# A change to a kernel

A Trainium2 kernel in raw Bass. Each change is traced through the code before it is run; then its result is given, and at the end why.

## The inputs

From the reference program:

~~~python
kernel_name = 'mk_decoder_postln_d2_seqx_r8_7ba2c5'
~~~

The reference program's inputs, by name, type and shape:

~~~text
x: float32 [4, 256, 128]
ctx_512: float32 [4, 1601, 64]
L0_attn_Wq: float32 [128, 128]
L0_attn_bq: float32 [128]
L0_attn_Wk: float32 [128, 128]
L0_attn_bk: float32 [128]
L0_attn_Wv: float32 [128, 128]
L0_attn_bv: float32 [128]
L0_attn_Wo: float32 [128, 128]
L0_attn_bo: float32 [128]
L0_xattn_Wk: float32 [128, 128]
L0_xattn_bk: float32 [128]
L0_xattn_Wq: float32 [128, 128]
L0_xattn_bq: float32 [128]
L0_xattn_Wv: float32 [128, 128]
L0_xattn_bv: float32 [128]
L0_xattn_Wck: float32 [64, 128]
L0_xattn_bck: float32 [128]
L0_xattn_Wcq: float32 [128, 128]
L0_xattn_bcq: float32 [128]
L0_xattn_Wcv: float32 [64, 128]
L0_xattn_bcv: float32 [128]
L0_xattn_Wp: float32 [128, 128]
L0_xattn_bp: float32 [128]
L0_ffn_Wg: float32 [8, 128]
L0_ffn_W1: float32 [8, 256, 128]
L0_ffn_b1: float32 [8, 256]
L0_ffn_W2: float32 [8, 256, 128]
L0_ffn_b2: float32 [8, 256]
L0_ffn_W3: float32 [8, 128, 256]
L0_ffn_b3: float32 [8, 128]
L1_attn_w_in: float32 [128, 256]
L1_attn_b_in: float32 [256]
L1_attn_w_gx: float32 [8, 32, 16]
L1_attn_b_gx: float32 [128]
L1_attn_w_ga: float32 [8, 32, 16]
L1_attn_b_ga: float32 [128]
L1_attn_a_real_param: float32 [128]
L1_attn_a_imag_param: float32 [128]
L1_attn_w_out: float32 [256, 128]
L1_attn_b_out: float32 [128]
L1_xattn_Wq: float32 [128, 128]
L1_xattn_bq: float32 [128]
L1_xattn_Wk: float32 [64, 128]
L1_xattn_bk: float32 [128]
L1_xattn_Wv: float32 [64, 128]
L1_xattn_bv: float32 [128]
L1_ffn_w1_w: float32 [512, 128]
L1_ffn_w1_s: float32 [512]
L1_ffn_w2_w: float32 [512, 128]
L1_ffn_w2_s: float32 [512]
L1_ffn_h1_w: float32 [512, 512]
L1_ffn_h1_s: float32 [512]
L1_ffn_h2_w: float32 [512, 512]
L1_ffn_h2_s: float32 [512]
L1_ffn_w3_w: float32 [128, 512]
L1_ffn_w3_s: float32 [128]
~~~

## The kernel

This version passes the check below. Parts that the changes do not touch are left out, as marked.

~~~python
from contextlib import ExitStack
import numpy as np
import concourse.bass as bass
from concourse import mybir
ALU = mybir.AluOpType
ACT = mybir.ActivationFunctionType
AX = mybir.AxisListType
F32 = mybir.dt.float32
BF16 = mybir.dt.bfloat16
F32R = mybir.dt.float32r
U32 = mybir.dt.uint32
NB, TQ, C = 4, 256, 128
T = NB * TQ
H, HD = 16, 8
TK, CC = 1601, 64
NKT = (TK + 127) // 128
KLAST = TK - 128 * (NKT - 1)
NG = H // 4
NU = NB * NG
NST = NKT + 2
ROWS = 6 * HD
KROWS = ROWS + 2
GROUP = 64
VW = HD + 1
E, DFF = 8, 256
HID = 512
CH = 512
NCH = T // CH
# ... lines 29 to 34 stand in the diff
HALVES, TURN = 15, -1
P_RING, S2_RING = 4, 3
S1_LEAD = 7
MASKED = -1e30
EXP_LN = "natural_log_exp_and_others"
# ... lines 40 to 42 left out
def columns_of(tensor, widths):
    at, views = 0, []
    for w in widths:
        views.append(tensor[:, at:at + w])
        at += w
# ... lines 48 to 58 left out
def decoder_program(nc, a, out):
    persistent = ExitStack()
    with persistent:
        def keep(name, shape, dt=F32):
            return persistent.enter_context(nc.sbuf_tensor(name, shape, dt))
# ... lines 64 to 66 left out
        def sems(stack, *names):
            made = [sem_owner[0].enter_context(nc.semaphore(n)) for n in names]
            if sem_owner[0] is first_sems:
                first_named.extend(made)
            return made
        X = keep("X", [C, T])
        R = keep("R", [C, T])
        base = keep("base", [128, a["base"].shape[1]])
# ... lines 75 to 82 stand in the diff
        def ln_parts(stack, tag, psum_c, psum_v, r_ready, apart=False, buffers=None):
            sq, lnv, rstd = buffers or [stack.enter_context(nc.sbuf_tensor(f"{tag}_{n}", [C, T], F32)) for n in ("sq", "ln", "rstd")]
            centred, squared, var_ready, lnv_ready, rstd_ready, x_ready = sems(
                stack, *[f"{tag}_{n}" for n in ("centred", "squared", "var", "lnv", "rstd", "x")])
# ... lines 87 to 117 left out
        def slot(name, shape, dt):
            return slots_scope.enter_context(nc.sbuf_tensor(name, shape, dt))
        kc = [slot(f"kc{s}", [128, 2, TK], BF16) for s in range(SLOTS)]
        ks = [slot(f"ks{s}", [128, 2, TQ], BF16) for s in range(SLOTS)]
        qq = [slot(f"qq{s}", [128, 2, 2, TQ], BF16) for s in range(SLOTS)]
# ... lines 123 to 126 left out
        def held(scope, name, shape, dt=F32):
            return scope.enter_context(nc.sbuf_tensor(name, shape, dt))
# ... lines 129 to 131 left out
        with ExitStack() as x_scope:
            xk = held(x_scope, "xk", [C, 3, T], BF16)
            xq = held(x_scope, "xq", [C, 3, 2, T], BF16)
# ... lines 135 to 148 left out
        with ExitStack() as st:
            prob = held(st, "prob", [128, P_RING, 4, TQ])
            with ExitStack() as parts_scope:
                proj_w = held(parts_scope, "proj_w", [128, a["proj_w"].shape[1]])
                hi, mid, low = (held(parts_scope, n, [C, 2, TK], BF16) for n in ("hi", "mid", "low"))
# ... lines 154 to 156 left out
            below = held(st, "below", [128, (4 * 3 * TK + 4 * 2 * CH + 4 * a["proj_w"].shape[1] + 128) // 4 - 2 * 9 * DFF])
            vst = held(st, "vst", [128, NB, NG, NKT, 4 * VW])
            vss = held(st, "vss", [128, NB, NG, 2, 4 * VW])
            pm = held(st, "pm", [128, 2, 4, 2, 4])
            nm = held(st, "nm", [128, 2, 2, 4])
            mrow = [held(st, f"mrow{s}", [16, 2, 128], BF16) for s in range(SLOTS)]
# ... lines 163 to 165 left out
            o_ps = ps[:, S2_RING, :]
# ... lines 167 to 169 left out
            o_chan = kt
            (ld_qk, ld_att, ld_bias, ld_base, ld_proj, ones_set, filled, masks_cast) = sems(
                st, "ld_qk", "ld_att", "ld_bias", "ld_base", "ld_proj", "ones_set", "filled", "masks_cast")
            ld_x = sems(st, "ld_x0", "ld_x1")
# ... lines 174 to 179 stand in the diff
                 "qk", "qk_sb", "ksq", "qsq", "ksum", "ksum_sb", "v", "v_sb", "s", "e1", "p", "o", "rden", "otok", "t", "ochan",
                 "wo", "r")])
            (j_ps, j_hi, j_rem, j_mid, c_low, x_low, v_ps, v_sb, v_act) = sems(
                st, "j_ps", "j_hi", "j_rem", "j_mid", "c_low", "x_low", "v_ps", "v_sb", "v_act")
            slot_in = sems(st, *[f"slot_in{s}" for s in range(SLOTS)])
            self_in = sems(st, *[f"self_in{s}" for s in range(SLOTS)])
# ... lines 186 to 192 stand in the diff
            rden_in = persistent.enter_context(nc.semaphore("rden_in"))
            (raw_split,) = sems(st, "raw_split")
            groups = [("kc", 0), ("qc", 0), ("qs", 0), ("ks", 0), ("qc", 1), ("qs", 1), ("ks", 1), ("kc", 1), ("kc", 2), ("kc", 3)]
            wx = {"ks": wx_ks, "qs": wx_qs, "qc": wx_qc}
            x_bias = {"ks": "bks", "qs": "bqs", "qc": "bqc"}
            pieces = []
            for gi, (kind, n) in enumerate(groups):
# ... lines 200 to 206 stand in the diff
                if kind == "kc":
# ... lines 208 to 217 stand in the diff
                return (x_low if low_on_dve(j) else c_low), sum(low_on_dve(i) == low_on_dve(j) for i in range(j + 1))
# ... lines 219 to 225 stand in the diff
                else:
                    engine.wait_ge(v_act, n - DVE_VALUES + 1)
            by_chunk = ps[:, 4:8, :].rearrange("p (c k) n -> p c k n", k=2)
            pe_ln, pe_ln2, act_ln, act_ln2, dve_ln, x_ready = ln_parts(st, "ln1", by_chunk[:, :, 0], by_chunk[:, :, 1], g_r,
                                                                       buffers=(qsq, *ln1_buffers))
            s1_order = []
            for m in range(NU):
# ... lines 233 to 235 left out
                s1_order += [(m, i) for i in range(1, HALVES)]
            s1_order.append((NU - 1, TURN))
            s1_at = {what: n for n, what in enumerate(s1_order)}
            def wait_s1_free(engine, n):
                if n < 2:
                    engine.wait_ge(x_ready, n + 1)
                    return
                m, i = s1_order[n - 2]
                if i == TURN:
                    engine.wait_ge(mrow_ready, m + 1)
                else:
                    engine.wait_ge(s1_read, HALVES * m + i + 1)
            def head_rows(e, rows=ROWS):
                return slice(GROUP * e, GROUP * e + rows)
            with nc.Block() as block:
                @block.sync
                def _(sp):
# ... lines 253 to 285 stand in the diff
                        sp.wait_ge(mrow_ready, m + 1)
                        for e in range(2):
                            for part in range(2):
                                at = GROUP * e + ROWS + part
                                sp.dma_start(qq[s][at:at + 1, :, :, :].rearrange("o k j (t q) -> o (k j t) q", t=2),
                                             mrow[s][8 * e:8 * e + 8, part, :]).then_inc(max_in[s], 16)
                    for c in range(NCH):
                        at = slice(c * CH, (c + 1) * CH)
                        sp.dma_start(X[:, at], a["x_t"][:, at]).then_inc(ld_x[c], 16)
# ... lines 295 to 302 stand in the diff
                    load_split("qc", 0)
# ... lines 304 to 327 stand in the diff
                    for part in range(3):
                        sp.dma_start(rden_rows[4 * part:4 * part + 4, 0:NU - 1, :], den_part[:, part, :]).then_inc(rden_in, 16)
                    sp.wait_ge(rden_in, 48)
                @block.gpsimd
                def _(pool):
                    for s in range(SLOTS):
                        pool.memset(kc[s][:], 1.0).then_inc(filled, 1)
                        pool.memset(ks[s][:], 1.0).then_inc(filled, 1)
                    pool.dma_start(masks_f[:], a["masks"]).then_inc(ld_masks, 16)
                    pool.wait_ge(filled, 2 * SLOTS)
                    def low_part(j):
                        wait_parts_left(pool, j)
                        pool.wait_ge(j_mid, j + 1)
                        pool.tensor_tensor(parts_of(j)[2], rem[:, j % 2, 0:pieces[j][2]], parts_of(j)[1],
                                           ALU.subtract).then_inc(c_low, 1)
                    def parts_out(b):
                        j = last_piece[groups.index(("kc", b))]
# ... lines 345 to 366 stand in the diff
                        if e >= 2:
                            pool.wait_ge(parts_left[r], 32 * (e // 2))
                        pool.dma_start(raw[r][:], a["wexp"][e, :, 0:3 * DFF]).then_inc(raw_in, 16)
                        pool.wait_ge(raw_in, 16 * (e + 1))
# ... lines 371 to 374 left out
                        for part, src in enumerate((raw_high[r], raw_low[r])):
                            pool.dma_start(exp_scr[e, part], src[:].bitcast(F32)).then_inc(parts_left[r], 16)
                    slabs = [(b, c0, min(3 * DFF, TKE - c0)) for b in range(NB) for c0 in range(0, TKE, 3 * DFF)]
                    for i, (b, c0, w) in enumerate(slabs):
                        k, r = E + i, i % 2
                        pool.wait_ge(parts_left[r], 32 * (k // 2))
                        whole = min(w, TK - c0)
                        top, rest = (part[r][0:CC, 0:w] for part in (raw_high, raw_low))
                        if whole < w:
                            pool.tensor_copy(top[:, whole:], ctx_t[0:CC, b, TK - 1:])
                        pool.tensor_copy(top[:, 0:whole], ctx_t[0:CC, b, c0:c0 + whole]).then_inc(raw_split, 1)
# ... lines 386 to 391 left out
                        for part, half in enumerate((top, rest)):
                            pool.dma_start(ctx_scr[part, :, b, c0:c0 + w], half.bitcast(F32)).then_inc(parts_left[r], 16)
# ... lines 394 to 397 left out
                def _(pe):
                    def keys(j):
                        gi, c0, w = pieces[j]
                        kind, n = groups[gi]
                        if j >= 2:
                            pe.wait_ge(j_rem, j - 1)
                        if kind == "kc":
                            pe.wait_ge(ld_ctx[n], 16)
                            pe.matmul(ps[:, j % 2, 0:w], wck, ctx_t[:, n, c0:c0 + w], start=True, stop=True).then_inc(j_ps, 1)
                        else:
                            pe.wait_ge(x_ready, n + 1)
                            pe.matmul(ps[:, j % 2, 0:w], wx[kind], X[:, c0:c0 + w], start=True, stop=True).then_inc(j_ps, 1)
                    def values(n):
                        if n >= 2:
                            wait_values_out(pe, n - 2)
                        b, t0, count = values_order[n] if values_order[n][0] != "x" else (values_order[n][1], None, 2)
                        w = H * VW
                        if t0 is not None:
                            pe.wait_ge(ld_ctx[b], 16)
                        for i in range(count):
                            if t0 is None:
                                last = pe.matmul(ps[:, 2 + n % 2, i * w:(i + 1) * w],
                                                 X[:, (2 * b + i) * 128:(2 * b + i + 1) * 128], wv_x, start=True, stop=True)
                            else:
                                t = t0 + i
                                k = 128 if t < NKT - 1 else KLAST
                                last = pe.matmul(ps[0:k, 2 + n % 2, i * w:(i + 1) * w],
                                                 ctx_t[:, b, t * 128:t * 128 + k], wcv, start=True, stop=True)
                        last.then_inc(v_ps, 1)
# ... lines 427 to 484 left out
                    keys(1)
# ... lines 486 to 491 left out
                    keys(2)
# ... lines 493 to 495 left out
                    keys(3)
                    pe_ln(1)
                    values(0)
                    pe_ln2(1)
                    keys(4)
                    keys(5)
                    values(1)
                    for i in range(3):
                        keys(6 + i)
                        values(2 + i)
# ... lines 506 to 515 stand in the diff
                            done = pe.matmul(o, ident_b[rows, half, :], mask[rows, half, :].unsqueeze(1).to_broadcast([64, 2, 128]),
                                             start=False, stop=(half == 1), skip_group_check=True)
                        return done
                    def score_part(m, i, e):
                        s, n = m % SLOTS, s1_at[m, i]
                        bank = s1[:, n % 2, e, :]
                        rows = head_rows(e)
                        if i < 12:
                            jt, c = i // 3, i % 3
                            j, t = jt // 2, jt % 2
                            return pe.matmul(bank, qq[s][rows, 0, j, t * 128:(t + 1) * 128], kc[s][rows, j, c * 512:(c + 1) * 512],
                                             start=True, stop=True)
                        if i == 12:
                            for jt in range(4):
                                j, t = jt // 2, jt % 2
                                last = pe.matmul(bank[:, jt * KLAST:(jt + 1) * KLAST], qq[s][rows, 0, j, t * 128:(t + 1) * 128],
                                                 kc[s][rows, j, 1536:TK], start=(jt == 0), stop=True, skip_group_check=True)
# ... lines 533 to 540 left out
                    def score_wait(m, i):
                        if i == 0:
                            pe.wait_ge(slot_in[m % SLOTS], SLOT_INC * (m // SLOTS + 1))
                        if i == 13:
                            pe.wait_ge(self_in[m % SLOTS], SELF_INC * (m // SLOTS + 1))
# ... lines 546 to 571 left out
                    def outputs(n, t):
                        pe.wait_ge(exp_done, 2 * (NST * n + t) + 2)
                        if t == 0:
                            pe.wait_ge(*((o_copied, n) if n else (o_zero, 1)))
                        b, g = n // NG, n % NG
                        k = KLAST if t == NKT - 1 else 128
                        kind, q0 = (0, 0) if t < NKT else (1, 128 * (t - NKT))
# ... lines 579 to 584 left out
                        last.then_inc(av_done, 1)
# ... lines 586 to 592 left out
                    def scores_and_half(g, h):
                        n, t = g // NST, g % NST
                        if t == 0:
                            pe.wait_ge(max_in[n % SLOTS], MAX_INC * (n // SLOTS + 1))
                        m, i = h // HALVES, h % HALVES
                        more = m < NU
# ... lines 599 to 607 left out
                        if more and i == 0:
                            turn_maxima(m - 1)
                        if h == NU * HALVES:
                            turn_maxima(NU - 1)
# ... lines 612 to 621 stand in the diff
                    for g in range(NU * NST):
                        scores_and_half(g, g + HALVES + S1_LEAD)
                        if g >= 2:
                            outputs((g - 2) // NST, (g - 2) % NST)
                    for t in (NST - 2, NST - 1):
                        outputs(NU - 1, t)
                @block.scalar
                def _(act):
# ... lines 630 to 633 left out
                    for b in range(NB):
                        act.dma_start(ctx_t[0:CC, b, :], a["ctx_t"][:, b, :]).then_inc(ld_ctx[b], 16)
                    act.wait_ge(ld_bias, 16)
                    for c in range(NCH):
                        for i, (dst, bias) in enumerate(((qt, "bq0"), (kt, "bk0"))):
                            act.wait_ge(g_qk, 2 * c + i + 1)
                            act.activation(dst[:, c * CH:(c + 1) * CH], ps[:, 4 + 2 * c + i, :], ACT.Identity,
                                           bias=col[bias]).then_inc(g_qk_sb, 1)
                    def high(j):
                        gi, c0, w = pieces[j]
                        kind, b = groups[gi]
                        act.wait_ge(j_ps, j + 1)
                        wait_parts_left(act, j)
                        if kind == "kc":
                            act.activation(parts_of(j)[0], ps[:, j % 2, 0:w], ACT.Copy).then_inc(j_hi, 1)
                        else:
                            act.activation(parts_of(j)[0], ps[:, j % 2, 0:w], ACT.Identity,
                                           bias=col[x_bias[kind]]).then_inc(j_hi, 1)
                    def middle(j):
                        act.wait_ge(j_rem, j + 1)
                        act.activation(parts_of(j)[1], rem[:, j % 2, 0:pieces[j][2]], ACT.Copy).then_inc(j_mid, 1)
                    def values(n):
                        act.wait_ge(v_ps, n + 1)
                        b, t0, count = values_order[n]
                        k = 128 if t0 + count < NKT else KLAST
                        act.activation(vst[0:k, b, :, t0:t0 + count, :], ps[0:k, 2 + n % 2, 0:count * H * VW].rearrange(
                            "p (t g n) -> p g t n", t=count, g=NG), ACT.Copy).then_inc(v_act, 1)
# ... lines 661 to 673 left out
                    high(0)
                    numerators(2)
                    middle(0)
                    numerators(3)
                    high(1)
                    turned(0)
                    middle(1)
                    act_ln(0)
                    high(2)
                    turned(1)
                    middle(2)
                    act_ln2(0)
                    high(3)
                    act_ln(1)
# ... lines 688 to 707 stand in the diff
                    for g in range(NU * NST):
                        n, t = g // NST, g % NST
                        p = KLAST if t == NKT - 1 else 128
                        q0 = 0 if t < NKT else 128 * (t - NKT)
                        w = TQ - q0
                        for e in range(2):
                            k = 2 * g + e
                            if e == 0 and g >= P_RING:
                                act.wait_ge(av_done, g - P_RING + 1)
# ... lines 717 to 722 left out
                    copy_out(NU - 1)
                @block.vector
                def _(dve):
                    dve.memset(ctx_t[CC:128], 1.0).then_inc(ones_set, 1)
                    dve.memset(v0[:, :, C:C + 1], 1.0)
                    def squares(c):
                        at = slice(c * CH, (c + 1) * CH)
                        dve.wait_ge(g_qk_sb, 2 * c + 2)
                        dve.tensor_tensor(ksq[:, at], kt[:, at], kt[:, at], ALU.mult).then_inc(g_ksq, 1)
                        dve.tensor_tensor(qsq[:, at], qt[:, at], qt[:, at], ALU.mult).then_inc(g_qsq, 1)
                    def own_values(c):
                        dve.wait_ge(g_v, c + 1)
                        dve.tensor_tensor(v0[:, 4 * c:4 * c + 4, 0:C], ps[:, 2 + c, :].rearrange("p (t n) -> p t n", t=4),
                                          bv0.unsqueeze(1).to_broadcast([128, 4, C]), ALU.add).then_inc(g_v_sb, 1)
# ... lines 737 to 739 left out
                    def rest(j):
                        gi, c0, w = pieces[j]
                        kind, b = groups[gi]
                        dve.wait_ge(j_hi, j + 1)
                        if j >= 2:
                            dve.wait_ge(j_mid, j - 1)
                            dve.wait_ge(*lows(j - 2))
                        high = parts_of(j)[0]
                        if kind == "kc":
                            dve.tensor_tensor(rem[:, j % 2, 0:w], ps[:, j % 2, 0:w], high, ALU.subtract).then_inc(j_rem, 1)
                        else:
                            dve.scalar_tensor_tensor(out=rem[:, j % 2, 0:w], in0=ps[:, j % 2, 0:w], scalar=col[x_bias[kind]],
                                                     in1=high, op0=ALU.add, op1=ALU.subtract).then_inc(j_rem, 1)
                    def low_part(j):
                        dve.wait_ge(j_mid, j + 1)
                        dve.tensor_tensor(parts_of(j)[2], rem[:, j % 2, 0:pieces[j][2]], parts_of(j)[1],
                                          ALU.subtract).then_inc(x_low, 1)
                    def values(n):
                        dve.wait_ge(v_ps, n + 1)
                        if values_order[n][0] == "x":
                            b = values_order[n][1]
                            dve.tensor_tensor(vss[:, b], ps[:, 2 + n % 2, 0:2 * H * VW].rearrange(
                                "p (t g n) -> p g t n", t=2, g=NG), bv_x.rearrange("p (g n) -> p g n", g=NG).unsqueeze(
                                    2).to_broadcast([128, NG, 2, 4 * VW]), ALU.add).then_inc(v_sb, 1)
                            return
                        b, t0, count = values_order[n]
                        k = 128 if t0 + count < NKT else KLAST
                        dve.tensor_copy(vst[0:k, b, :, t0:t0 + count, :], ps[0:k, 2 + n % 2, 0:count * H * VW].rearrange(
                            "p (t g n) -> p g t n", t=count, g=NG)).then_inc(v_sb, 1)
                    def divide(b):
                        o = ps[:, 4 + b, 0:2 * (C + 1)].rearrange("p (i n) -> p i n", i=2)
                        dve.wait_ge(g_o, b + 1)
                        dve.reciprocal(rden[:, 2 * b:2 * b + 2].unsqueeze(2), o[:, :, C:C + 1]).then_inc(g_rden, 1)
# ... lines 773 to 791 left out
                    rest(1)
# ... lines 793 to 795 left out
                    rest(2)
                    residual(1)
                    dve_ln(0)
                    rest(3)
                    values(0)
                    dve_ln(1)
                    rest(4)
                    rest(5)
                    low_part(4)
                    values(1)
                    rest(6)
                    low_part(5)
                    values(2)
                    low_part(6)
                    for i in range(2):
                        rest(7 + i)
                        values(3 + i)
# ... lines 813 to 820 stand in the diff
                        banks = s1[:, n % 2, :, :]
                        if i < 12:
                            jt, c = i // 3, i % 3
                            dve.tensor_reduce(pm[:, m % 2, c, :, jt], banks, AX.X, ALU.max).then_inc(s1_read, 1)
                        elif i == 12:
# ... lines 826 to 833 left out
                    def combine(m):
                        dve.wait_ge(s1_read, HALVES * (m + 1))
                        dve.tensor_reduce(nm[:, :, 0, :], pm[:, m % 2].rearrange("p c e i -> p e i c"), AX.X, ALU.max,
                                          negate=True).then_inc(nm_ready, 1)
                    def row(m):
                        n, u = s1_at[m, TURN], m % SLOTS
# ... lines 840 to 842 left out
                        dve.tensor_tensor(mrow[u][:, 1, :], s1[0:16, n % 2, 0, 0:128], mrow[u][:, 0, :],
                                          ALU.subtract).then_inc(mrow_ready, 1)
                    for m in range(NU):
                        for i in range(HALVES):
# ... lines 847 to 858 stand in the diff
        def right(name, shape, dt=F32):
            return persistent.enter_context(nc.sbuf_tensor(name, shape, dt, side="right"))
        up_w = [[right(f"up_{part}{s}", [128, 2 * DFF], F32R) for part in ("high", "low")] for s in range(2)]
        down_w = [[right(f"down_{part}{s}", [128, DFF], F32R) for part in ("high", "low")] for s in range(2)]
# ... lines 863 to 865 left out
        emit_rest(nc, a, out, keep, sems, first_sems, first_named, ln_parts, X, R, ctx_t, col, o_all, (outputs_scope, slots_scope), later, rden_rows, rden_in,
                  (up_w, down_w, exp_bias, up_in, down_in, exp_scr), b3, comb_scr, ctx_scr)
def emit_rest(nc, a, out, keep, sems, first_sems, first_named, ln_parts, X, R, ctx_t, col, o_all, scopes, later, rden_rows, rden_in, experts, b3,
# ... lines 869 to 871 left out
    def load_up(sp, e, s):
        for part in range(2):
            src = parts_of_all[part, bass.ds(e, 1), :, 0:2 * DFF].rearrange("o p n -> (o p) n")
            sp.dma_start(up_w[s][part][:].bitcast(F32), src).then_inc(up_in[s], 16)
        sp.dma_start(exp_bias[s][:], a["wexp"][bass.ds(e, 1), :, 3 * DFF:].rearrange("o p n -> (o p) n")).then_inc(up_in[s], 16)
    def load_down(sp, e, s):
        for part in range(2):
            src = parts_of_all[part, bass.ds(e, 1), :, 2 * DFF:].rearrange("o p n -> (o p) n")
            sp.dma_start(down_w[s][part][:].bitcast(F32), src).then_inc(down_in[s], 16)
    with ExitStack() as st:
        def sb(name, shape, dt=F32):
            return st.enter_context(nc.sbuf_tensor(name, shape, dt))
# ... lines 884 to 900 left out
        (den_in, den_done, spread_b, spreads, y2s, ys, proj, r_ready, gates, chain, expd, combs, comb_ps, comb_sb, stored) = sems(
# ... lines 902 to 904 left out
        with nc.Block() as block:
            @block.sync
            def _(sp):
                sp.dma_start(den[:, 0, :], o_all[HD:128:32, NU - 1, :]).then_inc(den_in, 16)
# ... lines 909 to 912 left out
                for part in range(3):
                    sp.dma_start(rden_rows[4 * part:4 * part + 4, NU - 1, :], den_part[:, part, :]).then_inc(rden_in, 16)
# ... lines 915 to 1021 left out
    with ExitStack() as st:
        def sb(name, shape, dt=F32):
            return st.enter_context(nc.sbuf_tensor(name, shape, dt))
# ... lines 1025 to 1030 left out
        hh = [sb(f"hh_{part}", [128, 4, CH], F32R) for part in ("high", "low")]
        xa = [sb(f"x4_{part}", [C, T], F32R) for part in ("high", "low")]
        ps = st.enter_context(nc.psum_tensor("ps4", [128, 8, 512], F32))
        comb_in = sems(st, "comb_in0", "comb_in1")
        (x_split, full_done, high_done, ld, later_in, gv_ready, sg_done, hv_done, h_done, w3_done, out_done, r_ready) = sems(
# ... lines 1036 to 1040 left out
        with nc.Block() as block:
            @block.sync
            def _(sp):
                sp.dma_start(comb_r[:], comb_scr).then_inc(ld, 16)
                def load_comb(e, s):
                    sp.dma_start(comb_bc[s][:], comb_scr[bass.ds(e, 1), :].to_broadcast([128, T])).then_inc(comb_in[s], 16)
# ... lines 1047 to 1063 left out
            def _(pe):
# ... lines 1065 to 1074 left out
                def up(i, s, k):
# ... lines 1076 to 1079 left out
                    for m in range(2):
                        at = m * DFF + f * 128
# ... lines 1082 to 1142 left out
            def _(dve):
                dve.sem_inc(hv_done, GV_FREE)
                for c in range(NCH):
                    at = slice(c * CH, (c + 1) * CH)
                    dve.tensor_copy(xa[0][:, at], X[:, at]).then_inc(x_split, 1)
                    dve.wait_ge(x_split, 2 * c + 1)
                    dve.tensor_tensor(xa[1][:, at], X[:, at], xa[0][:, at], ALU.subtract).then_inc(x_split, 1)
# ... lines 1150 to 1179 left out
    with ExitStack() as st:
        def sb(name, shape, dt=F32):
            return st.enter_context(nc.sbuf_tensor(name, shape, dt))
# ... lines 1183 to 1186 left out
        v.update(t5=v["thi"], t6=v["tlo"], sq=v["ga"], carry=carry)
# ... lines 1188 to 1191 left out
        (xh, xh_sb, gate_ps, gate_sb, spc, spe, spd, mags, nrm_out, u_ready, trig, y_ps, r_ready,
         chain, act_chain) = sems(st, "xh", "xh_sb", "gate_ps", "gate_sb", "spc", "spe", "spd", "mags",
# ... lines 1194 to 1348 left out
    with ExitStack() as st:
        def sb(name, shape, dt=F32):
            return st.enter_context(nc.sbuf_tensor(name, shape, dt))
# ... lines 1352 to 1358 left out
        qk_high, qk_low = (sb(f"qk_{part}", [2 * CC, T], F32R) for part in ("high", "low"))
# ... lines 1360 to 1370 left out
        o_ps = st.enter_context(nc.psum_tensor("o6", [128, 512], F32))
        fin = st.enter_context(nc.psum_tensor("fin6", [128, 512], F32))
        (q_ps, q_sb, qk_ps, qk_sb, s1_ready, s1_red, row_ps, row_sb, s2_ready, exp_done, av_done, o_sb, fin_ps,
         drec, att_done, r_ready, split, ffn_in, set_up, bkq_ps, bkq_sb, nm_done, row_high, qk_part) = sems(st, *[f"b6_{n}" for n in (
# ... lines 1375 to 1378 left out
        with nc.Block() as block:
# ... lines 1380 to 1396 left out
            def _(pe):
# ... lines 1398 to 1403 left out
                def query_major(b, t):
                    n = 2 * b + t
                    if t == 0:
                        pe.wait_ge(qk_sb, 1 + b // (NB // NCH))
# ... lines 1408 to 1426 left out
                def scores_t(b, p):
# ... lines 1428 to 1430 left out
                    at = slice(b * TQ, (b + 1) * TQ)
# ... lines 1432 to 1445 left out
                def outputs(b, p):
# ... lines 1447 to 1452 left out
                    last.then_inc(av_done, 1)
# ... lines 1454 to 1487 left out
            def _(act):
# ... lines 1489 to 1491 left out
                for b in range(NB):
                    for p in range(PAIRS):
                        k = b * PAIRS + p
                        act.wait_ge(s2_ready, k + 1)
                        if k >= 3:
                            act.wait_ge(av_done, k - 2)
# ... lines 1498 to 1508 left out
            def _(dve):
                dve.memset(osb[:], 0.0)
                def split_qk(c):
                    at = slice(c * CH, (c + 1) * CH)
                    dve.wait_ge(qk_ps, c + 1)
                    dve.tensor_copy(qk_high[:, at], s2[:, c, :]).then_inc(qk_part, 1)
                    dve.wait_ge(qk_part, c + 1)
                    dve.tensor_tensor(qk_low[:, at], s2[:, c, :], qk_high[:, at], ALU.subtract).then_inc(qk_sb, 1)
                def maxima(b):
                    for t in range(2):
# ... lines 1519 to 1522 left out
                        if n == 0:
                            dve.wait_ge(bkq_ps, 1)
                            dve.tensor_copy(bkq[:], o_ps[:, 0:2 * NB]).then_inc(bkq_sb, 1)
# ... lines 1526 to 1529 left out
                def row(b):
                    at = slice(b * TQ, (b + 1) * TQ)
# ... lines 1532 to 1534 left out
                    dve.tensor_copy(shift[0:33, at], fin[0:33, 0:TQ]).then_inc(row_high, 1)
                    dve.wait_ge(row_high, b + 1)
                    dve.tensor_tensor(shift[32:33, at], fin[32:33, 0:TQ], shift[32:33, at], ALU.subtract).then_inc(row_sb, 1)
# ... lines 1538 to 1541 left out
                for b in range(NB):
# ... lines 1543 to 1545 left out
                    dve.wait_ge(av_done, PAIRS * (b + 1))
                    dve.tensor_copy(osb[0:CC, b % 2, :], o_ps[0:CC, 0:TQ])
                    dve.reciprocal(osb[CC:CC + 1, b % 2, :], o_ps[CC:CC + 1, 0:TQ]).then_inc(o_sb, 1)
# ... lines 1549 to 1558 left out
    with ExitStack() as st:
        def sb(name, shape, dt=F32):
            return st.enter_context(nc.sbuf_tensor(name, shape, dt))
        NM = HID // 128
        xa = [sb(f"x7_{n}", [C, T], F32R) for n in ("high", "low")]
# ... lines 1564 to 1567 left out
        place += [[sb(f"h_{part}{n}", [128, NM, CH], F32R) for part in ("high", "low")] for n in (1, 2)]
# ... lines 1569 to 1572 left out
        (x_split, full_done, high_done, g1_done, g2_done, up_ps, sg_done, ha_done, h1_ps, hb_done, h2_ps, hc_done, y_ps, r_ready, stored) = sems(
# ... lines 1574 to 1578 left out
        with nc.Block() as block:
# ... lines 1580 to 1592 left out
            def _(pe):
                def passes(o, weight, m, x, first, last):
                    high, low = (w[:, m * 128:(m + 1) * 128] for w in weight)
# ... lines 1596 to 1606 left out
                def hidden(name, src, src_ready, banks, emptied, ready):
                    for k, (c, m) in enumerate(tiles):
# ... lines 1609 to 1614 left out
                        done.then_inc(ready, 1)
# ... lines 1616 to 1628 left out
            def _(act):
# ... lines 1630 to 1636 left out
                def gelus(scale, banks, ready, done, read, read_before):
                    for k, (c, m) in enumerate(tiles):
                        act.wait_ge(ready, k + 1)
# ... lines 1640 to 1656 left out
            def _(dve):
                for c in range(NCH):
                    at = slice(c * CH, (c + 1) * CH)
                    dve.tensor_copy(xa[0][:, at], X[:, at]).then_inc(x_split, 1)
                    dve.wait_ge(x_split, 2 * c + 1)
                    dve.tensor_tensor(xa[1][:, at], X[:, at], xa[0][:, at], ALU.subtract).then_inc(x_split, 1)
# ... lines 1663 to 1671 left out
                def split_layer(dst, done, ready, base_count, place_read):
                    for k, (c, m) in enumerate(tiles):
                        dve.wait_ge(ready, k + 1)
                        if m == 0 and place_read[c]:
                            dve.wait_ge(*place_read[c])
                        high, low = (part[:, m, :] for part in dst[c])
                        dve.tensor_copy(high, whole[:, k % 4, :]).then_inc(high_done, 1)
                        dve.wait_ge(high_done, base_count + k + 1)
                        dve.tensor_tensor(low, whole[:, k % 4, :], high, ALU.subtract).then_inc(done, 1)
# ... lines 1681 to 1771 left out
    for n, src in (("s1", "w1_s"), ("s2", "w2_s"), ("sh1", "h1_s"), ("sh2", "h2_s")):
# ... lines 1773 to 1788 left out
~~~

## The check

Each version is built for the chip and then run in the instruction-level simulator with its race detector on. The run must end, and the outputs must be finite and agree with the reference within bounds. A version can fail by a data race, a semaphore race, a deadlock, NaN or inf, wrong values, a read of memory that it has not written, or a refusal by the build. The simulator fills memory that was never written with NaN and refuses most reads of bytes that still belong to an earlier tile.

## Change 1, to the kernel above

~~~diff
--- before.py
+++ after.py
@@ -29,6 +29,7 @@
 TKE = TK + TK % 2
 EPS = 1e-5
 SCALE = float(np.float32(1.0 / np.sqrt(HD)))
+PART_AT = (1, 2, 0)
 KPART = (0, 0, 0, 1, 1, 2)
 QPART = (0, 1, 2, 0, 1, 0)
 SLOTS = 4
@@ -75,8 +76,8 @@
         mean_out, averager, ident, biases = columns_of(base, [C, C, 128, len(BIAS_COLUMNS)])
         ctx_t = keep("ctx_t", [128, NB, TK])
         col = {n: biases[:, i:i + 1] for i, n in enumerate(BIAS_COLUMNS)}
-        kc_scr = nc.dram_tensor("kc_scr", [3, NB, 128, TK], BF16).ap()
-        xs_scr = {n: nc.dram_tensor(f"{n}_scr", [NB, 6, 128, TQ], BF16).ap() for n in ("ks", "qs", "qc")}
+        kc_scr = nc.dram_tensor("kc_scr", [NB, 64, 6, 2, TK], BF16).ap()
+        xs_scr = {n: nc.dram_tensor(f"{n}_scr", [NB, 64, 6, 2, TQ], BF16).ap() for n in ("ks", "qs", "qc")}
         exp_scr = nc.dram_tensor("exp_scr", [E, 2, 128, 3 * DFF], F32).ap()
         comb_scr = nc.dram_tensor("comb_scr", [E, T], F32).ap()
         ctx_scr = nc.dram_tensor("ctx_scr", [2, CC, NB, TKE], F32).ap()
@@ -174,6 +175,9 @@
             ld_masks, later_in, raw_in, *parts_left = (persistent.enter_context(nc.semaphore(n)) for n in (
                 "ld_masks", "later_in", "raw_in", "parts_left0", "parts_left1"))
             j_out = [persistent.enter_context(nc.semaphore(n)) for n in ("j_out0", "j_out1")]
+            (first_out,) = sems(st, "first_out")
+            FIRST_SLABS = ((0, 0, 512), (1, 512, 512), (3, 1024, TK - 1024))
+            KEYS_OUT = ((first_out, 96 * len(FIRST_SLABS)), (j_out[1], 96), (j_out[0], 96), (j_out[1], 192))
             ld_ctx = sems(st, *[f"ld_ctx{b}" for b in range(NB)])
             (g_qk, g_qk_sb, g_ksq, g_qsq, g_ksum, g_ksum_sb, g_v, g_v_sb, g_s, g_e1, g_p, g_o, g_rden, g_otok, g_t, g_ochan,
              g_wo, g_r) = sems(st, *[f"g_{n}" for n in (
@@ -186,7 +190,7 @@
             max_in = sems(st, *[f"max_in{s}" for s in range(SLOTS)])
             X_KINDS = ("qc", "qs", "ks")
             x_out = {n: sems(st, *[f"{n}_out{b}" for b in range(NB)]) for n in X_KINDS}
-            SLOT_INC, SELF_INC, MAX_INC = 16 * 8, 16 * 4, 16 * 4
+            SLOT_INC, SELF_INC, MAX_INC = 16 * 4, 16 * 4, 16 * 4
             (den_in, den_done, s1_ready, s1_read, pm_done, nm_ready, m1_done, mrow_ready, s2_ready, exp_done, av_done,
              o_zero, o_copied) = sems(st, "den_in", "den_done", "s1_ready", "s1_read", "pm_done", "nm_ready",
                                                "m1_done", "mrow_ready", "s2_ready", "exp_done", "av_done", "o_zero", "o_copied")
@@ -200,7 +204,7 @@
                 pieces += [(gi, c0, min(512, TK - c0)) for c0 in range(0, TK, 512)] if kind == "kc" else [(gi, n * CH, CH)]
             last_piece = [max(j for j, p in enumerate(pieces) if p[0] == gi) for gi in range(len(groups))]
             is_ctx = [groups[p[0]][0] == "kc" for p in pieces]
-            FIRST_X, SECOND_X, SECOND_KEYS, LATE_KEYS = 4, 7, 10, 14
+            FIRST_X, SECOND_X, LATE_KEYS = 4, 7, 10
             def parts_of(j):
                 gi, c0, w = pieces[j]
                 kind, n = groups[gi]
@@ -208,10 +212,10 @@
                     return [buf[:, n % 2, c0:c0 + w] for buf in (hi, mid, low)]
                 if kind == "ks":
                     return [xk[:, part, c0:c0 + w] for part in range(3)]
-                return [xq[:, part, ("qc", "qs").index(kind), c0:c0 + w] for part in (1, 2, 0)]
+                return [xq[:, part, ("qc", "qs").index(kind), c0:c0 + w] for part in PART_AT]
             def wait_parts_left(engine, j):
                 if is_ctx[j] and groups[pieces[j][0]][1] >= 2:
-                    engine.wait_ge(j_out[groups[pieces[j][0]][1] % 2], 16 * 3)
+                    engine.wait_ge(*KEYS_OUT[groups[pieces[j][0]][1] - 2])
             def low_on_dve(j):
                 return FIRST_X <= j < SECOND_X
             def lows(j):
@@ -219,7 +223,8 @@
             ctx_values = {b: [(b, t0, min(3, NKT - t0)) for t0 in range(0, NKT, 3)] for b in range(NB)}
             values_order = [*ctx_values[0], *[("x", b) for b in range(NB)], *ctx_values[1], *ctx_values[2], *ctx_values[3]]
             DVE_VALUES = 1 + max(n for n, v in enumerate(values_order) if v[0] == "x")
-            LATE_VALUES = DVE_VALUES + 3
+            late_keys = dict(zip([*range(8), *range(13, 17)], range(LATE_KEYS, len(pieces))))
+            late_values = dict(zip([1, 3, 5, 7, *range(8, 13), 14, *range(16, 21)], range(DVE_VALUES, len(values_order))))
             def wait_values_out(engine, n):
                 if n < DVE_VALUES:
                     engine.wait_ge(v_sb, n + 1)
@@ -253,33 +258,26 @@
                     def load_context(m):
                         s, b, g = m % SLOTS, m // NG, m % NG
                         for e in range(2):
-                            at, row = GROUP * e, 32 * g + 16 * e
-                            for part, r0, copies in ((0, 0, 3), (1, 3, 2), (2, 5, 1)):
-                                src = kc_scr[part, b, row:row + 16, :].rearrange("(c j) t -> c (j t)", j=2)
-                                sp.dma_start(kc[s][at + HD * r0:at + HD * (r0 + copies)],
-                                             src.unsqueeze(0).to_broadcast([copies, HD, 2 * TK])).then_inc(slot_in[s], 16)
+                            row = 16 * g + HD * e
+                            sp.dma_start(kc[s][head_rows(e)], kc_scr[b, row:row + HD].rearrange(
+                                "c r j t -> (c r) (j t)")).then_inc(slot_in[s], 16)
                     def split_out(kind, b):
                         j = last_piece[groups.index((kind, b // 2))]
                         sp.wait_ge(j_hi, j + 1)
                         sp.wait_ge(j_mid, j + 1)
                         sp.wait_ge(*lows(j))
                         q = slice(b * TQ, (b + 1) * TQ)
-                        if kind == "ks":
-                            for part, r0, copies in ((0, 0, 3), (1, 3, 2), (2, 5, 1)):
-                                sp.dma_start(xs_scr[kind][b, r0:r0 + copies].rearrange("r p t -> p r t"),
-                                             xk[:, part:part + 1, q].to_broadcast([C, copies, TQ])).then_inc(x_out[kind][b], 16)
-                        else:
-                            for p0_, p1_, r0 in ((0, 3, 0), (1, 3, 3), (1, 2, 5)):
-                                sp.dma_start(xs_scr[kind][b, r0:r0 + p1_ - p0_].rearrange("r p t -> p r t"),
-                                             xq[:, p0_:p1_, ("qc", "qs").index(kind), q]).then_inc(x_out[kind][b], 16)
+                        for r in range(6):
+                            src = xk[:, KPART[r], q] if kind == "ks" else xq[:, PART_AT[QPART[r]], ("qc", "qs").index(kind), q]
+                            sp.dma_start(xs_scr[kind][b, :, r], src).then_inc(x_out[kind][b], 16)
                     def load_split(kind, m):
                         s, b, g = m % SLOTS, m // NG, m % NG
                         if g == 0:
-                            sp.wait_ge(x_out[kind][b], 16 * 3)
+                            sp.wait_ge(x_out[kind][b], 16 * 6)
                         for e in range(2):
-                            at, row = GROUP * e, 32 * g + 16 * e
-                            dst = ks[s][at:at + ROWS] if kind == "ks" else qq[s][at:at + ROWS, ("qc", "qs").index(kind)]
-                            src = xs_scr[kind][b, :, row:row + 16, :].rearrange("r (c j) t -> r c (j t)", j=2)
+                            row = 16 * g + HD * e
+                            dst = ks[s][head_rows(e)] if kind == "ks" else qq[s][head_rows(e), ("qc", "qs").index(kind)]
+                            src = xs_scr[kind][b, row:row + HD].rearrange("c r j t -> (c r) (j t)")
                             sp.dma_start(dst, src).then_inc(slot_in[s] if kind == "qc" else self_in[s], 16)
                     def max_rows(m):
                         s = m % SLOTS
@@ -295,8 +293,14 @@
                     sp.dma_start(biases, a["base"][:, 3 * C:]).then_inc(ld_bias, 16)
                     sp.dma_start(att_w[:, 2 * C:], a["att_w"][:, 2 * C:]).then_inc(ld_att, 16)
                     sp.dma_start(base[:, 0:3 * C], a["base"][:, 0:3 * C]).then_inc(ld_base, 16)
+                    for j, c0, w in FIRST_SLABS:
+                        for ready, part in (((j_hi, j + 1), hi), ((j_mid, j + 1), mid), (lows(j), low)):
+                            sp.wait_ge(*ready)
+                            for r in range(6):
+                                if (hi, mid, low)[KPART[r]] is part:
+                                    sp.dma_start(kc_scr[0, :, r, :, c0:c0 + w], part[:, 0, c0:c0 + w]).then_inc(first_out, 16)
                     sp.wait_ge(filled, 2 * SLOTS)
-                    sp.wait_ge(j_out[0], 16 * 3)
+                    sp.wait_ge(*KEYS_OUT[0])
                     load_context(0)
                     split_out("qc", 0)
                     split_out("qs", 0)
@@ -304,24 +308,22 @@
                     split_out("ks", 0)
                     load_split("qs", 0)
                     load_split("ks", 0)
-                    for m in (1, 2):
-                        load_context(m)
+                    def load_unit(n):
+                        if n % NG == 0:
+                            sp.wait_ge(*KEYS_OUT[n // NG])
+                        if n >= SLOTS:
+                            sp.wait_ge(av_done, NST * (n - SLOTS + 1))
+                        load_context(n)
                         for kind in X_KINDS:
-                            load_split(kind, m)
+                            load_split(kind, n)
+                    load_unit(1)
                     for m in range(NU):
                         max_rows(m)
-                        n = m + SLOTS - 1
-                        if m < 3:
+                        if m < NB - 1:
                             for kind in X_KINDS:
                                 split_out(kind, m + 1)
-                        if n < NU:
-                            if n % NG == 0:
-                                sp.wait_ge(j_out[n // NG % 2], 16 * 3 * (n // NG // 2 + 1))
-                            if m:
-                                sp.wait_ge(av_done, NST * m)
-                            load_context(n)
-                            for kind in X_KINDS:
-                                load_split(kind, n)
+                        if m + 2 < NU:
+                            load_unit(m + 2)
                     sp.wait_ge(o_copied, NU - 1)
                     sp.dma_start(den[:, 0, :], o_all[HD:128:32, 0:NU - 1, :]).then_inc(den_in, 16)
                     sp.wait_ge(den_done, 5)
@@ -345,22 +347,23 @@
                         pool.wait_ge(j_hi, j + 1)
                         pool.wait_ge(j_mid, j + 1)
                         pool.wait_ge(*lows(j))
-                        for part, src in enumerate((hi, mid, low)):
-                            pool.dma_start(kc_scr[part, b], src[:, b % 2, :]).then_inc(j_out[b % 2], 16)
+                        for r in range(6):
+                            src = (hi, mid, low)[KPART[r]]
+                            pool.dma_start(kc_scr[b, :, r], src[:, b % 2, :]).then_inc(j_out[b % 2], 16)
                     for j in range(len(pieces)):
                         if not low_on_dve(j):
                             low_part(j)
-                        if j == last_piece[0]:
+                        if j == 1:
                             pool.wait_ge(ld_masks, 16)
                             pool.tensor_copy(masks_b[:], masks_f[:]).then_inc(masks_cast, 1)
                             pool.wait_ge(masks_cast, 1)
-                        if j in last_piece and is_ctx[j]:
+                        if j in last_piece[1:] and is_ctx[j]:
                             parts_out(groups[pieces[j][0]][1])
                     pool.dma_start(b3[:], a["b3"]).then_inc(later_in, 16)
                     for n in FOR_BLOCK_3:
                         pool.dma_start(later[n][:], a[n]).then_inc(later_in, 16)
-                    for s in range(2):
-                        pool.wait_ge(j_out[s], 16 * 6)
+                    for b in range(NB):
+                        pool.wait_ge(*KEYS_OUT[b])
                     pool.wait_ge(v_act, len(values_order) - DVE_VALUES)
                     for e in range(E):
                         r = e % 2
@@ -506,10 +509,6 @@
                     keys(9)
                     for i in range(4):
                         values(5 + i)
-                    for i in range(4):
-                        keys(SECOND_KEYS + i)
-                        if i < 3:
-                            values(DVE_VALUES + i)
                     def add_mask(o, mask, e):
                         rows = slice(GROUP * e, GROUP * (e + 1))
                         for half in range(2):
@@ -612,10 +611,10 @@
                     pe.wait_ge(masks_cast, 1)
                     for h in range(HALVES + S1_LEAD):
                         half(h)
-                        if LATE_KEYS + h < len(pieces):
-                            keys(LATE_KEYS + h)
-                        if LATE_VALUES + h < len(values_order):
-                            values(LATE_VALUES + h)
+                        if h in late_keys:
+                            keys(late_keys[h])
+                        if h in late_values:
+                            values(late_values[h])
                     pe.wait_ge(j_rem, len(pieces))
                     for n in (DVE_VALUES - 1, len(values_order) - 1):
                         wait_values_out(pe, n)
@@ -688,20 +687,16 @@
                     middle(3)
                     act_ln2(1)
                     high(4)
-                    for j in range(5, SECOND_KEYS):
+                    for j in range(5, LATE_KEYS):
                         middle(j - 1)
                         high(j)
-                    for i in range(4):
-                        middle(SECOND_KEYS + i - 1)
-                        high(SECOND_KEYS + i)
-                        if i < 3:
-                            values(DVE_VALUES + i)
-                    for i in range(len(values_order) - LATE_VALUES):
-                        if LATE_KEYS + i <= len(pieces):
-                            middle(LATE_KEYS + i - 1)
-                        if LATE_KEYS + i < len(pieces):
-                            high(LATE_KEYS + i)
-                        values(LATE_VALUES + i)
+                    for h in range(HALVES + S1_LEAD):
+                        if h in late_keys or h - 1 in late_keys:
+                            middle(late_keys[h] - 1 if h in late_keys else late_keys[h - 1])
+                        if h in late_keys:
+                            high(late_keys[h])
+                        if h in late_values:
+                            values(late_values[h])
                     def copy_out(n):
                         act.wait_ge(av_done, NST * (n + 1))
                         act.activation(o_all[:, n, :], o_ps, ACT.Copy).then_inc(o_copied, 1)
@@ -813,8 +808,6 @@
                     rest(9)
                     for i in range(4):
                         values(5 + i)
-                    for i in range(4):
-                        rest(SECOND_KEYS + i)
                     def reduce_half(m, i):
                         n = s1_at[m, i]
                         dve.wait_ge(s1_ready, n + 1)
@@ -847,12 +840,12 @@
                             reduce_half(m, i)
                             if m and i == 0:
                                 row(m - 1)
-                            if m == 0 and LATE_KEYS + i < len(pieces):
-                                rest(LATE_KEYS + i)
+                            if m * HALVES + i in late_keys:
+                                rest(late_keys[m * HALVES + i])
+                            if m * HALVES + i == max(late_values) + 1:
+                                dve.wait_ge(v_act, len(values_order) - DVE_VALUES)
+                                dve.memset(o_ps, 0.0).then_inc(o_zero, 1)
                         combine(m)
-                        if m == 0:
-                            dve.wait_ge(v_act, len(values_order) - DVE_VALUES)
-                            dve.memset(o_ps, 0.0).then_inc(o_zero, 1)
                     row(NU - 1)
                     dve.wait_ge(den_in, 16)
                     reciprocals(dve, den, den_part, den_done)
~~~

### Trace

**Step 1. Hunks in diff order.**
- `PART_AT = (1, 2, 0)` is new: it names the places of high, mid and low in xq.
- `kc_scr` and `xs_scr` become `[NB, 64, 6, 2, ...]` in DRAM.
- `first_out`, `FIRST_SLABS` and `KEYS_OUT` are new; they are waited on with j_out.
- `SLOT_INC` goes from 16*8 to 16*4.
- `SECOND_KEYS` goes and `LATE_KEYS` is 10. `wait_parts_left` uses `KEYS_OUT`.
- `LATE_VALUES` becomes the dicts `late_keys` and `late_values`.
- SP: `load_context`, `split_out` and `load_split` take the new layout. The first slabs are stored by SP, and `load_unit` prefetches m+2 instead of m+3.
- Pool: `parts_out` issues six DMAs. Its b=0 call is gone, and the mask cast moves to j == 1.
- PE, ACT and DVE: late pieces (banks 0 and 1) and values (banks 2 and 3) follow the dicts. The `o_ps` memset moves.

**Step 2. Layout.** Does the new row order keep the products?
- Scratch index c with j is partition 2c+j. Old row 32g+16e+2c+j equals 2(16g+8e+c)+j, so the same channels load.
- A slot row is now 6c+r for kc, ks and qq alike, so the contraction is only permuted.
- r pairs KPART (0,0,0,1,1,2) with QPART (0,1,2,0,1,0): the same six products as before. xq holds high at 1, mid at 2 and low at 0, which is what `PART_AT[QPART[r]]` picks.
- `ROWS` is 48 and the max rows stay at 48 and 49.
- Shapes such as [64,2,w] from [128,w] have equal element counts. The old `[24,2,TK]` from `[3,8,2*TK]` shows that unequal dims build.

**Step 3. Counts.**
- slot_in gets 2 context and 2 qc DMAs, 64 = SLOT_INC. self_in gets 4, also 64.
- x_out gets 6*16 = 96, and the wait is `16 * 6`.
- first_out gets 3 slabs * 6 * 16 = 288, and the wait is 288.
- The kc0 pieces are j = 0..3 with w 512, 512, 512, 65. Slab (3, 1024, 577) waits for j=3 and so covers j=2 too.
- j_out[1] takes 96 for b=1, then 192 for b=3. The b=3 DMAs follow `high(18..21)`, which wait for 96, so no partial count of b=3 can stand in for b=1. The constants agree.

**Step 4. Can the SP prefetch of m+2 deadlock?**
- `max_rows(0)` needs row(0), which DVE runs after `reduce_half(1, 0)`. That needs slot 1, and `load_unit(1)` precedes it.
- `load_unit(m+2)` waits av_done >= 15*(m-1), the end of unit m-2. PE issues those outputs by g = 15(m-1)+1.
- Half (m+2, 0) is issued at g = 15(m+2)-22 = 15m+8, later. No cycle appears here.
- `load_unit(4)` waits j_out[1] >= 96 at m = 2, and `split_out(kind, 1)` was issued at m = 0.

**Step 5. The dicts by hand.**
- There are 22 pieces: kc1 is 10..13, kc2 is 14..17, kc3 is 18..21.
- `late_keys` maps h 0..7 to 10..17 and h 13..16 to 18..21.
- `values_order` has 5+4+15 = 24 entries and DVE_VALUES is 9. `late_values` has 15 keys for 9..23, the last at h = 20.
- PE: `keys(18)` at h=13 waits j_rem >= 17, which is rest(16) at DVE h=6. That is reachable.

**Step 6. The ACT loop by hand.** The line is `middle(late_keys[h] - 1 if h in late_keys else late_keys[h - 1])`, guarded by `h in late_keys or h - 1 in late_keys`.
- h=0: middle(9), high(10).
- h=1: middle(10), high(11).
- h=7: middle(16), high(17).
- h=8: 8 is absent and 7 is present, so middle(17).
- h=9..12: none.
- h=13: 13 is present, so middle(late_keys[13] - 1) = middle(17) again, then high(18).
- h=14: middle(18), high(19).
- h=17: middle(21).

Piece 17 is converted twice. j_mid ends at 23 for 22 pieces and is one ahead from h=13 on.

**Step 7. Is the second middle(17) ordered with the readers of its output?**
- It writes `parts_of(17)[1]`, mid[:, 0, 1536:1601].
- After the first middle(17), j_mid is 18. Pool's `low_part(17)` waits `j_mid, j + 1` = 18 and reads those bytes. `parts_out(2)` then has DMAs read mid[:, 0, :], announced on j_out[0].
- `middle` waits only `j_rem, j + 1`, met since rest(17). Neither c_low 18 nor j_out[0] 96 is awaited.
- An indirect order? ACT's values at h=8..12 wait v_ps. PE behind them waits on s1_read and values, and DVE up to there has run rest(17), whose last low wait is `lows(15)`. None covers piece 17's low part or its DMA.

The ACT write and the reads by Pool and by DMA are therefore unordered. That the rewritten bytes have the same value does not order the accesses.

**Step 8. Does the surplus count break more?**
- Pool's `low_part(18)` waits `wait_parts_left` (j_out[1] >= 96) and j_mid >= 19. The duplicate makes j_mid 19 before high(18) has run.
- Pool may then read rem[:, 0] before or during `rest(18)`, and mid[:, 1, 0:512] before middle(18) writes it.
- The same shift by one holds for pieces 19, 20 and 21, and `parts_out(3)` can pass j_mid 22 after middle(20).
- That is a second set of races, and stale kc1 parts would give wrong values.
- On DVE, rest(20) waits j_mid >= 19, which no longer shows middle(18) has read rem[:, 0].

Is it a semaphore race instead? All j_mid increments come from ACT's one FIFO stream, so the count itself is ordered.

**Step 9. Remaining places.**
- The `o_ps` memset runs at DVE h=21 (m=1, i=6), after v_act >= 15. Bank 3's last user is values(23), read by then. PE's outputs wait o_zero, and `values(23)` is issued before half(21), so no cycle forms.
- The mask cast at j == 1 comes after the ld_masks wait and needs nothing later.
- `wait_parts_left` for kc2 waits 288 on first_out, issued by SP before `load_context(0)`, which half(0) needs. It closes.
- Pool's final waits on `KEYS_OUT[b]` match step 3.

**Step 10. Weighing.** The new layout and counts hold. The gap between h=7 and h=13 in `late_keys` makes ACT run middle(17) twice. No order ties the second write to Pool's low_part(17) or to the parts_out(2) DMAs. The early j_mid then lets low_part(18) run against rest(18) and middle(18). These accesses are unordered on every schedule, so the race detector should report them before wrong values reach the final comparison. The forecast is a data race.

Verdict before the run: it fails with a data race (chance of passing: 4 in 100).

### Result

The version failed with a data race.

~~~text
RaceCondition: Single-core race (core 0)
WRITE(mid) without proper synchronization with prior op READ(mid) which is Pool instruction #36, but this WRITE is only synchronized with Pool instructions through #34.
Prior Instruction I-493 :  PL TensorTensor wait:S[j_mid]>=18 out=[dt.bfloat16@low_set+1536:[[3202, 128], [1, 65]]] in=[dt.float32@rem_set+512:[[1024, 128], [1, 65]], dt.bfloat16@mid_set+1536:[[3202, 128], [1, 65]]] op=AluOpType.subtract  update:S[c_low]++1
Current Instruction I-5006 : ACT Activation wait:S[j_rem]>=18 out=[dt.bfloat16@mid_set+1536:[[3202, 128], [1, 65]]] in=[dt.float32@rem_set+512:[[1024, 128], [1, 65]], 0, 1, 0] func=ActivationFunctionType.Copy  update:S[j_mid]++1
~~~

## Trying a fix

Steps 6 and 7 found this fault. The current instruction, ACT's I-5006 with `S[j_rem]>=18`, is the second `middle(17)`; it rewrites mid at +1536, which Pool's I-493, `low_part(17)`, reads. ACT is synchronized only through Pool's #34, not #36. Each `middle` must run once.

~~~diff
--- before.py
+++ after.py
@@ -692,6 +692,6 @@
                         high(j)
                     for h in range(HALVES + S1_LEAD):
-                        if h in late_keys or h - 1 in late_keys:
-                            middle(late_keys[h] - 1 if h in late_keys else late_keys[h - 1])
+                        if h == 0 or h - 1 in late_keys:
+                            middle(late_keys.get(h - 1, LATE_KEYS - 1))
                         if h in late_keys:
                             high(late_keys[h])
~~~

The loop now gives middle(9) at h=0, 10 to 17 at h=1 to 8, none at h=9 to 13, and 18 to 21 at h=14 to 17. So `j_mid` ends at 22 and counts pieces again, which also closes step 8's early reads. No wait or buffer changes, and at h=13 `high(18)` needs only increments already on their way. The remaining risk is a second fault in the new prefetch or the moved memset that this race hid. Chance of passing: 86 in 100.

The patched version passed the check.

The run confirms that the race is gone and that no second fault showed in the simulator; the patched version was not run on a chip. The patch cures the fault: middle(17) now has one call, and no wait is added. No overlap and no part of the change is given up. The pass covers the new layout, `load_unit` and the moved memset only together, not each alone. The other guard, at `high(late_keys[h])`, needed no mending.

## Why change 1 failed

The rule that decides the case is in the code and the message: a rewrite of a buffer must be ordered after every read of the bytes it replaces, even if the bytes are the same. Before the change `middle` needed no wait of its own for the readers of its piece, because the late pieces ran without a gap: `middle(LATE_KEYS + i - 1)` named each piece once.

A chip could be harmed too (not run): the extra increment takes `j_mid` to 19 before high(18). Pool's low_part(18) can then read `rem` and `mid` before rest(18) and middle(18) write them. The engines are independent processors ordered only by semaphores, as the Trainium skill's architecture page states.

The trace in hindsight. The forecast of a data race was right; steps 6 and 7 decided it. One number in step 7 is false: the `c_low` count that marks low_part(17) is 15, not 18, because `low_on_dve` sends pieces 4 to 6 to `x_low`. ACT's middle waits on no `c_low` count at all, so the conclusion stands. Other counts recheck: 22 pieces, `j_mid` ending at 23 in the failing version, 24 value entries, `late_values` keys up to 20, and 288 on `first_out`.

Step 8's second fault, the early `j_mid`, is not in the patched version, where each piece increments once. Its remark on rest(20) concerns the `j_mid` wait alone; `dve.wait_ge(j_hi, j + 1)` there needs high(20), which ACT issues after middle(18).

To carry over. When a software-pipelined loop is rescheduled through a table with gaps, list each stage's calls across the gap and confirm that every piece runs once. A repeated stage can rewrite a buffer that is still being read, and each extra increment puts its counting semaphore one ahead.
